# Splitting the first pair of expert weight tiles early, with the low parts on GpSimd, and reordering the statistics in the opening norms

A Trainium2 kernel in raw Bass, reviewed for correctness before it was run.

## The reference

~~~python
import numpy as np
import jax
import jax.numpy as jnp
def _softmax(x, axis=-1):
    return jax.nn.softmax(x, axis=axis)
def _gelu(x):
    return jax.nn.gelu(x, approximate=True)
def _silu(x):
    return jax.nn.silu(x)
def _sigmoid(x):
    return jax.nn.sigmoid(x)
def _layernorm(x, axis=-1, eps=1e-05):
    m = jnp.mean(x, axis=axis, keepdims=True)
    v = jnp.var(x, axis=axis, keepdims=True)
    return (x - m) / jnp.sqrt(v + eps)
def _scatter_add(tgt, idx, src, axis=0):
    return tgt.at[idx].add(src)
def _segment_sum(src, seg, n):
    return jax.ops.segment_sum(src, seg, n)
kernel_name = 'mk_cond_seq_d2_seqx_r2_1227d1'
def setup_inputs(seed: int=0):
    np.random.seed(seed)
    _w = jnp.asarray
    def _rec_inputs():
        import jax
        import jax.numpy as jnp
        _rk = jax.random.key(seed)
        x = -0.000125 + 0.9999 * jax.random.normal(jax.random.fold_in(_rk, 1), (16, 512, 512), jnp.float32)
        _lenS = 512 - jax.random.randint(jax.random.fold_in(_rk, 7), (16,), 0, max(1, 512 // 4) + 1, jnp.int32)
        _lenS2 = 512 - jax.random.randint(jax.random.fold_in(_rk, 8), (16,), 0, max(1, 512 // 4) + 1, jnp.int32)
        condB_t = jax.random.uniform(jax.random.fold_in(_rk, 11), (16,), jnp.float32, 0.0, 0.983423)
        itok_B_0_7 = jax.random.randint(jax.random.fold_in(_rk, 12), (16,), 0, 8, jnp.int32)
        return (x, condB_t, itok_B_0_7)
    x, condB_t, itok_B_0_7 = _rec_inputs()
    def _L0_cond_setup():
        import jax, jax.numpy as jnp
        import numpy as np
        import math
        B, S, D, E = (32, 512, 512, 128)
        def _layer_norm(x, gamma, beta, eps=1e-05):
            mean = jnp.mean(x, axis=(-2, -1), keepdims=True)
            var = jnp.mean(jnp.square(x - mean), axis=(-2, -1), keepdims=True)
            return (x - mean) * jax.lax.rsqrt(var + eps) * gamma + beta
        def _noise_encoding(t, channels):
            half = channels // 2
            freqs = jnp.exp(jnp.arange(half, dtype=jnp.float32) * (-math.log(10000.0) / (half - 1)))
            emb = 5000.0 * t[:, None] * freqs[None, :]
            return jnp.concatenate([jnp.sin(emb), jnp.cos(emb)], axis=1)
        key = jax.random.key(seed)
        ks = jax.random.split(key, 20)
        def lin(k, fan_in, shape):
            return jax.random.normal(k, shape, jnp.float32) / np.sqrt(fan_in)
        inp = {'x': jax.random.normal(ks[0], (B, S, D), jnp.float32), 't': jax.random.uniform(ks[1], (B,), jnp.float32), 'W1': lin(ks[2], E, (E, 4 * E)), 'b1': jnp.zeros((4 * E,), jnp.float32), 'W2': lin(ks[3], 4 * E, (4 * E, 4 * E)), 'b2': jnp.zeros((4 * E,), jnp.float32), 'Wsc': lin(ks[4], 4 * E, (4 * E, D)), 'bsc': jnp.zeros((D,), jnp.float32), 'Wsh': lin(ks[5], 4 * E, (4 * E, D)), 'bsh': jnp.zeros((D,), jnp.float32), 'gamma': jnp.ones((S, D), jnp.float32), 'beta': jnp.zeros((S, D), jnp.float32), 'W_in': lin(ks[6], D, (D, D)), 'b_in': jnp.zeros((D,), jnp.float32), 'W_out': lin(ks[7], D, (D, D)), 'b_out': jnp.zeros((D,), jnp.float32)}
        return inp
    _L0_cond_all = _L0_cond_setup()
    _L0_cond_in = {k: v for k, v in _L0_cond_all.items() if k in ('W1', 'b1', 'W2', 'b2', 'Wsc', 'bsc', 'Wsh', 'bsh', 'gamma', 'beta', 'W_in', 'b_in', 'W_out', 'b_out')}
    del _L0_cond_all
    def _L1_cond_setup():
        import jax, jax.numpy as jnp
        import numpy as np
        E, H, I = (8, 512, 2048)
        B, S = (4, 512)
        LN_EPS = 1e-12
        key = jax.random.key(seed)
        ks = jax.random.split(key, 8)
        x = jax.random.normal(ks[0], (B, S, H), dtype=jnp.float32)
        expert_idx = jax.random.randint(ks[1], (B,), 0, E, dtype=jnp.int64)
        Wi = jax.random.normal(ks[2], (E, H, I), dtype=jnp.float32) * 0.02
        bi = jnp.zeros((E, I), dtype=jnp.float32)
        Wo = jax.random.normal(ks[3], (E, I, H), dtype=jnp.float32) * 0.02
        bo = jnp.zeros((E, H), dtype=jnp.float32)
        gamma = jnp.ones((E, H), dtype=jnp.float32)
        beta = jnp.zeros((E, H), dtype=jnp.float32)
        return {'input_tensor': x, 'expert_idx': expert_idx, 'Wi': Wi, 'bi': bi, 'Wo': Wo, 'bo': bo, 'gamma': gamma, 'beta': beta}
    _L1_cond_all = _L1_cond_setup()
    _L1_cond_in = {k: v for k, v in _L1_cond_all.items() if k in ('Wi', 'bi', 'Wo', 'bo', 'gamma', 'beta')}
    del _L1_cond_all
    return {'x': x, 'condB_t': condB_t, 'itok_B_0_7': itok_B_0_7, 'L0_cond_W1': _L0_cond_in['W1'], 'L0_cond_b1': _L0_cond_in['b1'], 'L0_cond_W2': _L0_cond_in['W2'], 'L0_cond_b2': _L0_cond_in['b2'], 'L0_cond_Wsc': _L0_cond_in['Wsc'], 'L0_cond_bsc': _L0_cond_in['bsc'], 'L0_cond_Wsh': _L0_cond_in['Wsh'], 'L0_cond_bsh': _L0_cond_in['bsh'], 'L0_cond_gamma': _L0_cond_in['gamma'], 'L0_cond_beta': _L0_cond_in['beta'], 'L0_cond_W_in': _L0_cond_in['W_in'], 'L0_cond_b_in': _L0_cond_in['b_in'], 'L0_cond_W_out': _L0_cond_in['W_out'], 'L0_cond_b_out': _L0_cond_in['b_out'], 'L1_cond_Wi': _L1_cond_in['Wi'], 'L1_cond_bi': _L1_cond_in['bi'], 'L1_cond_Wo': _L1_cond_in['Wo'], 'L1_cond_bo': _L1_cond_in['bo'], 'L1_cond_gamma': _L1_cond_in['gamma'], 'L1_cond_beta': _L1_cond_in['beta']}
def reference(x, condB_t, itok_B_0_7, L0_cond_W1, L0_cond_b1, L0_cond_W2, L0_cond_b2, L0_cond_Wsc, L0_cond_bsc, L0_cond_Wsh, L0_cond_bsh, L0_cond_gamma, L0_cond_beta, L0_cond_W_in, L0_cond_b_in, L0_cond_W_out, L0_cond_b_out, L1_cond_Wi, L1_cond_bi, L1_cond_Wo, L1_cond_bo, L1_cond_gamma, L1_cond_beta):
    import jax
    import jax.numpy as jnp
    def _L0_cond_ref(x, t, W1, b1, W2, b2, Wsc, bsc, Wsh, bsh, gamma, beta, W_in, b_in, W_out, b_out):
        import jax, jax.numpy as jnp
        import numpy as np
        import math
        B, S, D, E = (32, 512, 512, 128)
        def _layer_norm(x, gamma, beta, eps=1e-05):
            mean = jnp.mean(x, axis=(-2, -1), keepdims=True)
            var = jnp.mean(jnp.square(x - mean), axis=(-2, -1), keepdims=True)
            return (x - mean) * jax.lax.rsqrt(var + eps) * gamma + beta
        def _noise_encoding(t, channels):
            half = channels // 2
            freqs = jnp.exp(jnp.arange(half, dtype=jnp.float32) * (-math.log(10000.0) / (half - 1)))
            emb = 5000.0 * t[:, None] * freqs[None, :]
            return jnp.concatenate([jnp.sin(emb), jnp.cos(emb)], axis=1)
        h = _noise_encoding(t, E)
        h = jax.nn.silu(h @ W1 + b1)
        h = h @ W2 + b2
        scale = (h @ Wsc + bsc)[:, None, :]
        shift = (h @ Wsh + bsh)[:, None, :]
        out = jax.nn.silu(scale * _layer_norm(x, gamma, beta) + shift)
        out = out @ W_in + b_in
        out = jax.nn.silu(scale * _layer_norm(out, gamma, beta) + shift)
        out = out @ W_out + b_out
        return out + x
    def _L1_cond_ref(input_tensor, expert_idx, Wi, bi, Wo, bo, gamma, beta):
        import jax, jax.numpy as jnp
        import numpy as np
        E, H, I = (8, 512, 2048)
        B, S = (4, 512)
        LN_EPS = 1e-12
        Wi_b = Wi[expert_idx]
        bi_b = bi[expert_idx]
        Wo_b = Wo[expert_idx]
        bo_b = bo[expert_idx]
        g_b = gamma[expert_idx]
        be_b = beta[expert_idx]
        h = jax.nn.gelu(jnp.einsum('bsh,bhi->bsi', input_tensor, Wi_b) + bi_b[:, None, :], approximate=False)
        o = jnp.einsum('bsi,bih->bsh', h, Wo_b) + bo_b[:, None, :]
        r = o + input_tensor
        mu = jnp.mean(r, axis=-1, keepdims=True)
        var = jnp.mean(jnp.square(r - mu), axis=-1, keepdims=True)
        y = (r - mu) * jax.lax.rsqrt(var + LN_EPS)
        return y * g_b[:, None, :] + be_b[:, None, :]
    x = _L0_cond_ref(x, condB_t, L0_cond_W1, L0_cond_b1, L0_cond_W2, L0_cond_b2, L0_cond_Wsc, L0_cond_bsc, L0_cond_Wsh, L0_cond_bsh, L0_cond_gamma, L0_cond_beta, L0_cond_W_in, L0_cond_b_in, L0_cond_W_out, L0_cond_b_out)
    x = _L1_cond_ref(x, itok_B_0_7, L1_cond_Wi, L1_cond_bi, L1_cond_Wo, L1_cond_bo, L1_cond_gamma, L1_cond_beta)
    return x
_drawn_inputs = setup_inputs
def setup_inputs(seed=0):
    import zlib
    import numpy as np
    out = dict(_drawn_inputs(seed))
    spreads = {'L0_cond_b1': (0.0, 0.1),
     'L0_cond_b2': (0.0, 0.1),
     'L0_cond_bsc': (0.0, 0.1),
     'L0_cond_bsh': (0.0, 0.1),
     'L0_cond_gamma': (1.0, 0.2),
     'L0_cond_beta': (0.0, 0.281),
     'L0_cond_b_in': (0.0, 0.1),
     'L0_cond_b_out': (0.0, 0.1),
     'L1_cond_bi': (0.0, 0.1),
     'L1_cond_bo': (0.0, 0.1),
     'L1_cond_gamma': (1.0, 0.2),
     'L1_cond_beta': (0.0, 0.1)}
    factors = {}
    for name, (base, spread) in spreads.items():
        noise = np.random.default_rng([zlib.crc32(name.encode()), seed]).standard_normal(out[name].shape)
        drawn = base * np.exp(spread * noise) if base else spread * noise
        out[name] = jnp.asarray(drawn.astype(out[name].dtype))
    for name, factor in factors.items():
        out[name] = (out[name] * factor).astype(out[name].dtype)
    return out
~~~

## The kernel before

This version passed the check below.

~~~python
from contextlib import ExitStack
import numpy as np
import concourse.bass as bass
from concourse import mybir
P = 128
F32 = mybir.dt.float32
F32R = mybir.dt.float32r
I32 = mybir.dt.int32
ACT = mybir.ActivationFunctionType
ALU = mybir.AluOpType
REDUCE_ADD = bass.bass_isa.ReduceOp.add
B, S, D = 16, 512, 512
EMB = 128
EXPERTS, HID = 8, 2048
DC = D // P
ST = S // P
HT = HID // P
STEPS = B * HT
PAIRS = STEPS // 2
LAG = 2
EPS_A = 1e-5
EPS_B = 1e-12
B1, B2, BSC, BSH, BIN, BOUT = (i * DC for i in range(6))
TURN_1 = 6.28125
TURN_2 = round((2 * np.pi - TURN_1) * 2**20) / 2**20
TURN_3 = float(2 * np.pi - TURN_1 - TURN_2)
ROUND = float(3 << 22)
PI_BELOW = 3.1415925
X_STATS, X_CENTRE, X_AFFINE, X_SILU, X_SPLIT, W_IN_AT = -3, -2, -1, 0, 1, 2
A_CENTRE, A_AFFINE, A_SILU, A_SPLIT, W_OUT_AT = 7, 8, 9, 10, 11
R_BIAS, R_EVAC, R_STATS, R_CENTRE, R_OUT = 0, 2, 6, 9, 11
TURN_AT = {2: (0, 1), 3: (1, 6), 4: (6, 11), 5: (11, 16)}
BLOCK = 32
QUADS = [(h, s) for h in range(P // BLOCK) for s in range(P // BLOCK)]
TURN = [0, 2, 1] + list(range(3, 2 * B))
H_BEFORE = {n: n - 1 for n in range(4, 2 * B)} | {1: 0, 3: 1}
def turn_of(b, which):
    return TURN[2 * b + which]
def block_a_due(k, at, tiles=1, first=2):
    for m in range(tiles):
        b, rest = divmod(k - at - m, HT)
        if rest == 0 and first <= b + 1 < B:
            yield b + 1, m
def last_norm_due(k, at):
    b, rest = divmod(k - at, HT)
    if rest == 0 and 0 <= b - 1 < B - 1:
        yield b - 1
def const_columns():
    half = EMB // 2
    step = np.float32(-np.log(10000.0) / (half - 1))
    freq = np.exp((np.arange(half, dtype=np.float32) * step).astype(np.float64)).astype(np.float32)
    turns = np.repeat(np.float32([0.0, 0.25]), half)
    radians = np.repeat(np.float32([0.0, np.pi / 2]), half)
    return np.stack([np.concatenate([freq, freq]), turns, radians], axis=1).astype(np.float32)
def build(nc, xT, t, itok, consts, small, W1, W2, Wsc, Wsh, gammaT, betaT, W_in, W_out,
          expert_w, expert_bi, expert_rows, y):
    ctx = ExitStack()
    with ctx:
        def sb(name, shape, dt=F32):
            return ctx.enter_context(nc.sbuf_tensor(name, shape, dt))
        def ps(name):
            return ctx.enter_context(nc.psum_tensor(name, [P, 512], F32))
        def sem(name):
            return ctx.enter_context(nc.semaphore(name))
        gamma_sb = sb("gamma_sb", [P, DC, S])
        beta_sb = sb("beta_sb", [P, DC, S])
        w_hi = [sb(f"w{n}_hi", [P, DC, D], F32R) for n in range(2)]
        w_lo = [sb(f"w{n}_lo", [P, DC, D], F32R) for n in range(2)]
        x_sb = [sb(f"x{n}", [P, DC, S]) for n in range(2)]
        work = sb("work", [P, DC, S])
        h_hi = sb("h_hi", [P, DC, S], F32R)
        h_lo = sb("h_lo", [P, DC, S], F32R)
        x2_hi = [sb(f"x2_hi{n}", [P, DC, S], F32R) for n in range(2)]
        x2_lo = [sb(f"x2_lo{n}", [P, DC, S], F32R) for n in range(2)]
        NSTAGE = 3
        stage = sb("stage", [P, NSTAGE, 2, 2, 512])
        NWI, NWO = 2, 3
        wi_hi = sb("wi_hi", [P, NWI, DC, P], F32R)
        wi_lo = sb("wi_lo", [P, NWI, DC, P], F32R)
        wo_hi = sb("wo_hi", [P, NWO, D], F32R)
        wo_lo = sb("wo_lo", [P, NWO, D], F32R)
        g_sb = sb("g_sb", [P, 2, S])
        NG = 3
        g_hi = sb("g_hi", [P, NG, S], F32R)
        g_lo = sb("g_lo", [P, NG, S], F32R)
        x2_turned = sb("x2_turned", [P, ST, D])
        r_sb = sb("r_sb", [P, ST, D])
        rows = sb("rows", [P, 3, D])
        bi_sb = sb("bi_sb", [P, 2, HT])
        cc = sb("cc", [P, 3])
        table_use = sb("table_use", [P, 1])
        small_sb = sb("small_sb", [P, 6 * DC])
        idx = sb("idx", [1, B], I32)
        t_sb = sb("t_sb", [P, B])
        enc = sb("enc", [P, 4, B])
        enc_sin = sb("enc_sin", [P, B])
        m1 = sb("m1", [P, DC, BLOCK])
        m2 = sb("m2", [P, DC, BLOCK])
        mlp_turned = [sb(f"mlp_turned{n}", [P, DC, BLOCK]) for n in range(3)]
        scale_sb = sb("scale_sb", [P, DC, B])
        shift_sb = sb("shift_sb", [P, DC, B])
        bn = sb("bn", [P, DC, 6])
        mv = sb("mv", [P, 2, 2])
        st_sum = sb("st_sum", [P, 2])
        st_tmp = sb("st_tmp", [P, 3])
        neg_mean_all = sb("neg_mean", [P, 4])
        rstd_all = sb("rstd", [P, 4])
        minus_half = sb("minus_half", [P, ST])
        bn_r = sb("bn_r", [P, ST, 6])
        mv_r = sb("mv_r", [P, ST, 2])
        ve_r = sb("ve_r", [P, ST])
        rstd_r = sb("rstd_r", [P, ST])
        w1_raw = g_sb[:, 0, :]
        w2_raw, wsc_raw, wsh_raw = (
            stage[:, n].rearrange("p a b n -> p (a b) n") for n in range(3))
        w_raw = [r_sb, x2_turned]
        out_acc = [ps(f"out_acc{n}") for n in range(ST)]
        hid_ps = [ps(f"hid_ps{n}") for n in range(2)]
        blk_ps = [ps(f"blk_ps{n}") for n in range(2)]
        ld_small, ld_t, ld_w1, ld_w2, ld_wsc, ld_wsh = (
            sem(f"ld_{n}") for n in ("small", "t", "w1", "w2", "wsc", "wsh"))
        ld_affine = [sem(f"ld_affine{c}") for c in range(DC)]
        ld_w_in = [sem(f"ld_w_in{c}") for c in range(DC)]
        ld_w_out = sem("ld_w_out")
        ld_x = [sem("ld_x0"), sem("ld_x1")]
        ld_stage = [sem(f"ld_stage{n}") for n in range(NSTAGE)]
        ld_bi = [sem("ld_bi0"), sem("ld_bi1")]
        ld_rows = sem("ld_rows")
        st_y = sem("st_y")
        s_enc = sem("s_enc")
        s_sin = sem("s_sin")
        s_mm1, s_mm2, s_mmsc, s_mmsh = (sem(f"s_mm{n}") for n in ("1", "2", "sc", "sh"))
        s_m1, s_m2, s_cond = sem("s_m1"), sem("s_m2"), sem("s_cond")
        s_pad = sem("s_pad")
        s_mturn = sem("s_mturn")
        s_whi, s_wlo = sem("s_whi"), sem("s_wlo")
        s_half = sem("s_half")
        s_bn = sem("s_bn")
        s_mv = sem("s_mv")
        s_pool = sem("s_pool")
        s_stat = sem("s_stat")
        s_cen, s_aff = sem("s_cen"), sem("s_aff")
        s_silu, s_hhi = sem("s_silu"), sem("s_hhi")
        s_hlo = sem("s_hlo")
        s_blk = sem("s_blk")
        s_a = sem("s_a")
        s_x2 = sem("s_x2")
        s_x2hi, s_x2lo = sem("s_x2hi"), sem("s_x2lo")
        s_wihi, s_wilo, s_wohi, s_wolo = (sem(f"s_{n}") for n in ("wihi", "wilo", "wohi", "wolo"))
        s_up = sem("s_up")
        s_gelu = sem("s_gelu")
        s_ghi, s_glo = sem("s_ghi"), sem("s_glo")
        s_down = sem("s_down")
        s_acc = sem("s_acc")
        s_turn = sem("s_turn")
        s_rbias = sem("s_rbias")
        s_r, s_rbn, s_rmv, s_rcen, s_rout = (sem(f"s_r{n}") for n in ("", "bn", "mv", "cen", "out"))
        s_rve, s_rstd = sem("s_rve"), sem("s_rstd")
        ticks = range(STEPS + LAG)
        def work_of(b, which):
            return r_sb if (b, which) == (1, 0) else work
        def neg_mean(b, which):
            return neg_mean_all[:, 2 * (b % 2) + which:2 * (b % 2) + which + 1]
        def rstd(b, which):
            return rstd_all[:, 2 * (b % 2) + which:2 * (b % 2) + which + 1]
        def a_of(b):
            return r_sb if b == 1 else work
        def h_of(b, which):
            return (x2_hi[1], x2_lo[1]) if (b, which) == (1, 0) else (h_hi, h_lo)
        def block_bank(b, which, m):
            if b == 0:
                return out_acc[m]
            if (b, which) == (1, 0):
                return (blk_ps + hid_ps)[m]
            return blk_ps[m % 2]
        block = ctx.enter_context(nc.Block())
        @block.sync
        def _(sp):
            chunked = "(c p) n -> p c n"
            sp.dma_start(t_sb[:, :], t.partition_broadcast(P)).then_inc(ld_t, 16)
            sp.dma_start(cc[:, :], consts).then_inc(ld_t, 16)
            sp.dma_start(w1_raw, W1).then_inc(ld_w1, 16)
            sp.dma_start(small_sb[:, :], small).then_inc(ld_small, 16)
            sp.dma_start(idx[:, :], itok.rearrange("(a b) -> a b", a=1)).then_inc(ld_small, 16)
            def load_whole(dst, src, done):
                sp.dma_start(dst[:, :, :], src.rearrange(chunked, p=P)).then_inc(done, 16)
            load_whole(w2_raw, W2, ld_w2)
            load_whole(x_sb[0], xT[0], ld_x[0])
            load_whole(wsc_raw, Wsc, ld_wsc)
            load_whole(wsh_raw, Wsh, ld_wsh)
            for c in range(DC):
                for dst, src, done in ((gamma_sb, gammaT, ld_affine), (beta_sb, betaT, ld_affine),
                                       (w_raw[0], W_in, ld_w_in)):
                    sp.dma_start(dst[:, c, :], src[c * P:(c + 1) * P, :]).then_inc(done[c], 16)
            load_whole(x_sb[1], xT[1], ld_x[1])
            load_whole(w_raw[1], W_out, ld_w_out)
            sp.wait_ge(ld_small, 32)
            def load_x(b):
                sp.wait_ge(s_turn, len(QUADS) * (b - 1))
                sp.dma_start(x_sb[b % 2][:, :, :], xT[b].rearrange(chunked, p=P)) \
                  .then_inc(ld_x[b % 2], 16)
            def load_pair(p, expert):
                slot = p % NSTAGE
                if p < NSTAGE:
                    sp.wait_ge((s_mm2, s_mmsc, s_mmsh)[p], 1)
                else:
                    sp.wait_ge(s_wolo, 2 * (p - NSTAGE) + 2)
                src = expert_w[bass.ds(expert, 1), p % (HT // 2)].rearrange("e p n -> p (e n)")
                sp.dma_start(stage[:, slot].rearrange("p a b n -> p (a b n)"), src) \
                  .then_inc(ld_stage[slot], 16)
            def load_bi(b, expert):
                if b >= 2:
                    sp.wait_ge(s_ghi, HT * (b - 1))
                sp.dma_start(bi_sb[:, b % 2, :], expert_bi[bass.ds(expert, 1)]
                             .rearrange("e p n -> p (e n)")).then_inc(ld_bi[b % 2], 16)
            def load_rows(b, expert):
                if b >= 1:
                    sp.wait_ge(s_rout, ST * b)
                sp.dma_start(rows[:, :, :].rearrange("p a n -> p (a n)"),
                             expert_rows[bass.ds(expert, 1), :].to_broadcast([P, 3 * D])) \
                  .then_inc(ld_rows, 16)
            def store_y(b):
                sp.wait_ge(s_rout, ST * (b + 1))
                sp.dma_start(y[b].rearrange("(s p) n -> p s n", p=P), r_sb[:, :, :]) \
                  .then_inc(st_y, 16)
            expert = sp.value_load(idx[0:1, 0:1], min_val=0, max_val=EXPERTS - 1)
            per = HT // 2
            load_bi(0, expert)
            for b in range(B):
                for j in range(per):
                    load_pair(per * b + j, expert)
                    if j == 0 and b >= 1:
                        if b >= 2:
                            store_y(b - 2)
                        load_rows(b - 1, row_expert)
                    if j == 4 and b + 2 < B:
                        load_x(b + 2)
                row_expert = expert
                if b + 1 < B:
                    expert = sp.value_load(idx[0:1, b + 1:b + 2], min_val=0, max_val=EXPERTS - 1)
                    load_bi(b + 1, expert)
            store_y(B - 2)
            load_rows(B - 1, row_expert)
            for s in range(ST):
                sp.wait_ge(s_rout, ST * (B - 1) + s + 1)
                sp.dma_start(y[B - 1, s * P:(s + 1) * P, :], r_sb[:, s, :]).then_inc(st_y, 16)
            sp.wait_ge(st_y, 16 * (B - 1 + ST))
        @block.tensor
        def _(pe):
            def layer(bank, src, w):
                for c in range(DC):
                    last = pe.matmul(bank[0:BLOCK, :], src[:, c, :], w[:, c, :],
                                     start=(c == 0), stop=(c == DC - 1))
                return last
            pe.wait_ge(ld_w1, 16)
            pe.wait_ge(s_sin, 1)
            for m in range(DC):
                last = pe.matmul(blk_ps[0][:, m * B:(m + 1) * B], w1_raw[:, m * P:(m + 1) * P],
                                 enc_sin[:, :], start=True, stop=True)
            last.then_inc(s_mm1, 1)
            pe.wait_ge(ld_w2, 16)
            pe.wait_ge(s_pad, 1)
            pe.wait_ge(s_m1, DC)
            layer(blk_ps[1], m1, w2_raw).then_inc(s_mm2, 1)
            pe.wait_ge(s_m2, 1)
            pe.wait_ge(ld_wsc, 16)
            layer(hid_ps[0], m2, wsc_raw).then_inc(s_mmsc, 1)
            pe.wait_ge(ld_wsh, 16)
            layer(hid_ps[1], m2, wsh_raw).then_inc(s_mmsh, 1)
            def three(dst, w, xs, start=False, stop=False):
                for i, (wp, xp) in enumerate(((0, 0), (0, 1), (1, 0))):
                    last = pe.matmul(dst, w[wp], xs[xp], start=start and i == 0, stop=stop and i == 2)
                return last
            def block_products(b, which, m, c):
                cols = slice(m * P, (m + 1) * P)
                hi, lo = h_of(b, which)
                return three(block_bank(b, which, m)[:, :],
                             (w_hi[which][:, c, cols], w_lo[which][:, c, cols]),
                             (hi[:, c, :], lo[:, c, :]), start=(c == 0), stop=(c == DC - 1))
            def first_block(b, which):
                if b == 1:
                    pe.wait_ge(s_cond, 2)
                order = [(m, c) for c in range(DC // 2) for m in range(DC)] + \
                        [(m, c) for m in range(DC) for c in range(DC // 2, DC)]
                for m, c in order:
                    if m == 0:
                        pe.wait_ge(s_wlo, DC * which + c + 1)
                        pe.wait_ge(s_hlo, DC * turn_of(b, which) + c + 1)
                    last = block_products(b, which, m, c)
                    if c == DC - 1:
                        last.then_inc(s_blk, 1)
            def block_tile(b, which, m):
                if m >= 2:
                    pe.wait_ge(s_x2 if which else s_a, DC * b + m - 1)
                elif which:
                    pe.wait_ge(s_a, DC * b + m + 3)
                else:
                    pe.wait_ge(s_x2, DC * (b - 1) + m + 3)
                for c in range(DC):
                    if m == 0:
                        pe.wait_ge(s_hlo, DC * turn_of(b, which) + c + 1)
                    last = block_products(b, which, m, c)
                last.then_inc(s_blk, 1)
            def up(k):
                b, i = divmod(k, HT)
                pe.wait_ge(s_wilo, k + 1)
                if k < 2:
                    pe.wait_ge(s_a, 2 * DC)
                else:
                    pe.wait_ge(s_ghi, k - 1)
                for c in range(DC):
                    if i == 0:
                        pe.wait_ge(s_x2lo, DC * b + c + 1)
                    last = three(hid_ps[k % 2][:, :], (wi_hi[:, k % NWI, c, :], wi_lo[:, k % NWI, c, :]),
                                 (x2_hi[b % 2][:, c, :], x2_lo[b % 2][:, c, :]),
                                 start=(c == 0), stop=(c == DC - 1))
                last.then_inc(s_up, 1)
            def down(k, tiles=range(ST)):
                b, i = divmod(k, HT)
                pe.wait_ge(s_wolo, k + 1)
                pe.wait_ge(s_glo, k + 1)
                for s in tiles:
                    if i == 0 and b >= 1:
                        pe.wait_ge(s_r, ST * (b - 1) + s + 1)
                    cols = slice(s * P, (s + 1) * P)
                    last = three(out_acc[s][:, :], (g_hi[:, k % NG, cols], g_lo[:, k % NG, cols]),
                                 (wo_hi[:, k % NWO, :], wo_lo[:, k % NWO, :]),
                                 start=(i == 0), stop=(i == HT - 1))
                    if i == HT - 1 and s < ST - 1:
                        last.then_inc(s_acc, 1)
                return last
            first_block(0, 0)
            first_block(1, 0)
            first_block(0, 1)
            for k in ticks:
                for b, m in block_a_due(k, W_IN_AT, DC):
                    block_tile(b, 0, m)
                for b, m in block_a_due(k, W_OUT_AT, DC, first=1):
                    block_tile(b, 1, m)
                if 0 <= k < STEPS:
                    up(k)
                if 0 <= k - LAG < STEPS - LAG:
                    down(k - LAG).then_inc(s_down, 1)
            for s in range(ST):
                for k in range(STEPS - LAG, STEPS):
                    last = down(k, [s])
            last.then_inc(s_down, LAG)
        @block.scalar
        def _(act):
            def copy(out, in_):
                return act.activation(out, in_, ACT.Copy)
            def load_table(function):
                act.activation(table_use[:, :], cc[:, 0:1], function)
            act.wait_ge(s_enc, 8)
            act.activation(enc_sin[:, :], enc[:, 3, :], ACT.Sin).then_inc(s_sin, 1)
            load_table(ACT.Silu)
            act.wait_ge(ld_small, 32)
            act.wait_ge(s_mm1, 1)
            for m in range(DC):
                act.activation(m1[:, m, 0:B], blk_ps[0][:, m * B:(m + 1) * B], ACT.Silu,
                               bias=small_sb[:, B1 + m:B1 + m + 1]).then_inc(s_m1, 1)
            def w_hi_part(n, c):
                act.wait_ge(ld_w_out if n else ld_w_in[c], 16)
                copy(w_hi[n][:, c, :], w_raw[n][:, c, :]).then_inc(s_whi, 1)
            def wi_hi_part(k):
                slot = k // 2 % NSTAGE
                act.wait_ge(ld_stage[slot], 16 * (k // 2 // NSTAGE + 1))
                if k >= NWI:
                    act.wait_ge(s_up, k - NWI + 1)
                copy(wi_hi[:, k % NWI].rearrange("p c n -> p (c n)"), stage[:, slot, k % 2, 0, :]) \
                    .then_inc(s_wihi, 1)
            def wo_hi_part(k):
                slot = k // 2 % NSTAGE
                if k >= NWO:
                    act.wait_ge(s_down, k - NWO + 1)
                copy(wo_hi[:, k % NWO, :], stage[:, slot, k % 2, 1, :]).then_inc(s_wohi, 1)
            def gelu(k):
                b, i = divmod(k, HT)
                if i == 0:
                    act.wait_ge(ld_bi[b % 2], 16 * (b // 2 + 1))
                act.wait_ge(s_up, k + 1)
                if k >= 2:
                    act.wait_ge(s_glo, k - 1)
                act.activation(g_sb[:, k % 2, :], hid_ps[k % 2][:, :], ACT.Gelu,
                               bias=bi_sb[:, b % 2, i:i + 1]).then_inc(s_gelu, 1)
                if k >= NG:
                    act.wait_ge(s_down, k - NG + 1)
                act.activation(g_hi[:, k % NG, :], hid_ps[k % 2][:, :], ACT.Gelu,
                               bias=bi_sb[:, b % 2, i:i + 1]).then_inc(s_ghi, 1)
            def silu(b, which, c):
                at = work_of(b, which)[:, c, :]
                act.wait_ge(s_aff, DC * turn_of(b, which) + c + 1)
                act.activation(at, at, ACT.Silu, scale=scale_sb[:, c, b:b + 1],
                               bias=shift_sb[:, c, b:b + 1]).then_inc(s_silu, 1)
            def h_hi_part(b, which, c):
                n = 2 * b + which
                if n in H_BEFORE:
                    act.wait_ge(s_blk, DC * (TURN[H_BEFORE[n]] + 1))
                act.wait_ge(s_silu, DC * turn_of(b, which) + c + 1)
                copy(h_of(b, which)[0][:, c, :], work_of(b, which)[:, c, :]).then_inc(s_hhi, 1)
            def a_evac(b, m):
                act.wait_ge(s_blk, DC * turn_of(b, 0) + m + 1)
                act.activation(a_of(b)[:, m, :], block_bank(b, 0, m)[:, :], ACT.Identity,
                               bias=small_sb[:, BIN + m:BIN + m + 1]).then_inc(s_a, 1)
            def x2_hi_part(b, m):
                if m == 0 and b >= 2:
                    act.wait_ge(s_up, HT * (b - 1))
                act.wait_ge(s_x2, DC * b + m + 1)
                copy(x2_hi[b % 2][:, m, :], x_sb[b % 2][:, m, :]).then_inc(s_x2hi, 1)
            def norm_end(b, which, chunks=range(DC)):
                for c in chunks:
                    silu(b, which, c)
                    h_hi_part(b, which, c)
            for c in range(DC - 1):
                w_hi_part(0, c)
            act.wait_ge(s_cond, 2)
            norm_end(0, 0, [0])
            w_hi_part(0, DC - 1)
            norm_end(0, 0, range(1, DC))
            for c in range(DC):
                w_hi_part(1, c)
            norm_end(1, 0, range(DC // 2))
            for m in range(DC):
                a_evac(0, m)
            norm_end(1, 0, range(DC // 2, DC))
            for k in range(NWI):
                wi_hi_part(k)
            norm_end(0, 1)
            for m in range(DC):
                a_evac(1, m)
            for m in range(DC):
                x2_hi_part(0, m)
            load_table(ACT.Gelu)
            for k in ticks:
                if 0 <= k - 1 < STEPS:
                    gelu(k - 1)
                if NWI <= k + 1 < STEPS:
                    wi_hi_part(k + 1)
                if 0 <= k < STEPS:
                    wo_hi_part(k)
                for b, m in block_a_due(k, W_OUT_AT, DC, first=1):
                    x2_hi_part(b, m)
                for which, (silu_at, split_at) in enumerate(((X_SILU, X_SPLIT), (A_SILU, A_SPLIT))):
                    for b, _ in block_a_due(k, silu_at, first=2 - which):
                        for c in range(DC):
                            silu(b, which, c)
                    for b, _ in block_a_due(k, split_at, first=2 - which):
                        for c in range(DC):
                            h_hi_part(b, which, c)
                for b, m in block_a_due(k, W_IN_AT, DC):
                    a_evac(b, m)
        @block.vector
        def _(dve):
            def lo_part(out, full, hi):
                return dve.tensor_tensor(out, full, hi.bitcast(F32), ALU.subtract)
            def stats(b, which, m):
                turn = turn_of(b, which)
                if which == 0:
                    dve.wait_ge(ld_x[b % 2], 16 * (b // 2 + 1))
                else:
                    dve.wait_ge(s_a, DC * b + m + 1)
                if turn >= 1:
                    dve.wait_ge(s_mv, turn)
                src = a_of(b) if which else x_sb[b % 2]
                dve.bn_stats(bn[:, m, :], src[:, m, :]).then_inc(s_bn, 1)
                if m == DC - 1:
                    dve.wait_ge(s_bn, DC * (turn + 1))
                    dve.bn_aggr(mv[:, which, :], bn[:, :, :]).then_inc(s_mv, 1)
            def centre(b, which, c):
                dve.wait_ge(s_stat, turn_of(b, which) + 1)
                if (b, which) == (0, 0):
                    dve.wait_ge(ld_affine[c], 32)
                elif (b, which) == (1, 0):
                    dve.wait_ge(s_wlo, DC)
                else:
                    dve.wait_ge(s_hlo, DC * turn_of(b, which))
                src = a_of(b) if which else x_sb[b % 2]
                dve.scalar_tensor_tensor(out=work_of(b, which)[:, c, :], in0=src[:, c, :],
                                         scalar=neg_mean(b, which),
                                         in1=gamma_sb[:, c, :], op0=ALU.add, op1=ALU.mult) \
                   .then_inc(s_cen, 1)
            def affine(b, which, c):
                at = work_of(b, which)[:, c, :]
                dve.wait_ge(s_cen, DC * turn_of(b, which) + c + 1)
                dve.scalar_tensor_tensor(out=at, in0=at, scalar=rstd(b, which),
                                         in1=beta_sb[:, c, :], op0=ALU.mult, op1=ALU.add) \
                   .then_inc(s_aff, 1)
            def h_lo_part(b, which, c):
                hi, lo = h_of(b, which)
                dve.wait_ge(s_hhi, DC * turn_of(b, which) + c + 1)
                lo_part(lo[:, c, :], work_of(b, which)[:, c, :], hi[:, c, :]).then_inc(s_hlo, 1)
            def x2_evac(b, m):
                dve.wait_ge(s_blk, DC * turn_of(b, 1) + m + 1)
                xm = x_sb[b % 2][:, m, :]
                bank = block_bank(b, 1, m)
                dve.scalar_tensor_tensor(out=xm, in0=bank[:, :],
                                         scalar=small_sb[:, BOUT + m:BOUT + m + 1], in1=xm,
                                         op0=ALU.add, op1=ALU.add).then_inc(s_x2, 1)
            def x2_lo_part(b, m):
                dve.wait_ge(s_x2hi, DC * b + m + 1)
                lo_part(x2_lo[b % 2][:, m, :], x_sb[b % 2][:, m, :], x2_hi[b % 2][:, m, :]) \
                    .then_inc(s_x2lo, 1)
            def turn(b, q):
                h, s = QUADS[q]
                if q == 0 and b >= 1:
                    dve.wait_ge(s_r, ST * b)
                quad = lambda t, n: t[BLOCK * n:BLOCK * (n + 1)]
                src = quad(x_sb[b % 2], h).rearrange("p c (t q j) -> p c t q j", q=P // BLOCK, j=BLOCK)
                dst = quad(x2_turned, s).rearrange("p t (c q j) -> p c t q j", q=P // BLOCK, j=BLOCK)
                dve.transpose(dst[:, :, :, h, :], src[:, :, :, s, :]).then_inc(s_turn, 1)
            def r_bias(b, s):
                dve.wait_ge(ld_rows, 16 * (b + 1))
                dve.wait_ge(s_turn, len(QUADS) * (b + 1))
                dve.tensor_tensor(x2_turned[:, s, :], x2_turned[:, s, :], rows[:, 0, :], ALU.add) \
                   .then_inc(s_rbias, 1)
            def gelu_lo_part(k):
                dve.wait_ge(s_ghi, k + 1)
                lo_part(g_lo[:, k % NG, :], g_sb[:, k % 2, :], g_hi[:, k % NG, :]).then_inc(s_glo, 1)
            def wi_lo_part(k):
                dve.wait_ge(s_wihi, k + 1)
                lo_part(wi_lo[:, k % NWI].rearrange("p c n -> p (c n)"),
                        stage[:, k // 2 % NSTAGE, k % 2, 0, :],
                        wi_hi[:, k % NWI].rearrange("p c n -> p (c n)")).then_inc(s_wilo, 1)
            def wo_lo_part(k):
                dve.wait_ge(s_wohi, k + 1)
                lo_part(wo_lo[:, k % NWO, :], stage[:, k // 2 % NSTAGE, k % 2, 1, :],
                        wo_hi[:, k % NWO, :]).then_inc(s_wolo, 1)
            def r_evac(b, s):
                if b >= 1:
                    dve.wait_ge(st_y, 16 * b)
                dve.wait_ge(s_rbias, ST * b + s + 1)
                if s < ST - 1:
                    dve.wait_ge(s_acc, (ST - 1) * b + s + 1)
                else:
                    dve.wait_ge(s_down, HT * (b + 1))
                dve.tensor_tensor(r_sb[:, s, :], out_acc[s][:, :], x2_turned[:, s, :], ALU.add) \
                   .then_inc(s_r, 1)
            def r_stats(b, s):
                dve.wait_ge(s_r, ST * b + s + 1)
                dve.bn_stats(bn_r[:, s, :], r_sb[:, s, :]).then_inc(s_rbn, 1)
            def r_mean_var(b, s):
                dve.wait_ge(s_rbn, ST * b + s + 1)
                dve.bn_aggr(mv_r[:, s, :], bn_r[:, s, :]).then_inc(s_rmv, 1)
            def r_centre(b, s):
                dve.wait_ge(s_rmv, ST * b + s + 1)
                dve.scalar_tensor_tensor(out=r_sb[:, s, :], in0=r_sb[:, s, :],
                                         scalar=mv_r[:, s, 0:1], in1=rows[:, 1, :],
                                         op0=ALU.subtract, op1=ALU.mult).then_inc(s_rcen, 1)
            def r_out(b, s):
                dve.wait_ge(s_rstd, ST * b + s + 1 if b == B - 1 else ST * (b + 1))
                dve.wait_ge(s_rcen, ST * b + s + 1)
                dve.scalar_tensor_tensor(out=r_sb[:, s, :], in0=r_sb[:, s, :],
                                         scalar=rstd_r[:, s:s + 1], in1=rows[:, 2, :],
                                         op0=ALU.mult, op1=ALU.add).then_inc(s_rout, 1)
            dve.memset(minus_half[:, :], -0.5).then_inc(s_half, 1)
            dve.wait_ge(ld_t, 32)
            ang, tmp, turns, red = (enc[:, n, :] for n in range(4))
            dve.tensor_scalar(ang, t_sb[:, :], 5000.0, cc[:, 0:1], ALU.mult, ALU.mult).then_inc(s_enc, 1)
            dve.wait_ge(s_enc, 1)
            dve.tensor_scalar(tmp, ang, float(1 / (2 * np.pi)), cc[:, 1:2], ALU.mult, ALU.add) \
               .then_inc(s_enc, 1)
            dve.wait_ge(s_enc, 2)
            dve.tensor_scalar(turns, tmp, ROUND, ROUND, ALU.add, ALU.subtract).then_inc(s_enc, 1)
            for n, (part, src) in enumerate(((TURN_1, ang), (TURN_2, red), (TURN_3, red))):
                dve.wait_ge(s_enc, 3 + n)
                dve.scalar_tensor_tensor(out=red, in0=turns, scalar=-part, in1=src,
                                         op0=ALU.mult, op1=ALU.add).then_inc(s_enc, 1)
            dve.wait_ge(s_enc, 6)
            dve.tensor_scalar(tmp, red, cc[:, 2:3], PI_BELOW, ALU.add, ALU.min).then_inc(s_enc, 1)
            dve.wait_ge(s_enc, 7)
            dve.tensor_scalar(red, tmp, -PI_BELOW, None, ALU.max).then_inc(s_enc, 1)
            def layer_out(n, bank, done, out, bias_col):
                dve.wait_ge(done, 1)
                cols = out.shape[2]
                src = bank[0:BLOCK, :].rearrange("p (m q j) -> p m q j", q=P // BLOCK, j=BLOCK)
                for q in range(P // BLOCK):
                    dve.transpose(mlp_turned[n][BLOCK * q:BLOCK * (q + 1), :, :], src[:, :, q, :]) \
                       .then_inc(s_mturn, 1)
                dve.wait_ge(s_mturn, P // BLOCK * (n + 1))
                bias = small_sb[:, bias_col:bias_col + DC].unsqueeze(2).to_broadcast([P, DC, cols])
                return dve.tensor_tensor(out[:, :, :], mlp_turned[n][:, :, 0:cols], bias, ALU.add)
            def norm_middle(b, which, first=0, then=None):
                for c in range(DC + 1):
                    if first <= c < DC:
                        centre(b, which, c)
                        affine(b, which, c)
                    if c >= 1:
                        h_lo_part(b, which, c - 1)
                    if then is not None and c == DC // 2:
                        for m in range(DC):
                            stats(*then, m)
            for m in range(DC):
                stats(0, 0, m)
            dve.wait_ge(ld_small, 32)
            layer_out(0, blk_ps[1], s_mm2, m2, B2).then_inc(s_m2, 1)
            layer_out(1, hid_ps[0], s_mmsc, scale_sb, BSC).then_inc(s_cond, 1)
            centre(0, 0, 0)
            affine(0, 0, 0)
            layer_out(2, hid_ps[1], s_mmsh, shift_sb, BSH).then_inc(s_cond, 1)
            norm_middle(0, 0, first=1, then=(1, 0))
            norm_middle(1, 0, then=(0, 1))
            for k in range(NWI):
                wi_lo_part(k)
            norm_middle(0, 1)
            for m in range(DC):
                stats(1, 1, m)
            for m in range(DC):
                x2_evac(0, m)
                if m >= 1:
                    x2_lo_part(0, m - 1)
            x2_lo_part(0, DC - 1)
            for k in ticks:
                for b in last_norm_due(k, R_EVAC):
                    for s in range(ST):
                        r_evac(b, s)
                if 0 <= k - 1 < STEPS:
                    gelu_lo_part(k - 1)
                if NWI <= k + 1 < STEPS:
                    wi_lo_part(k + 1)
                if 0 <= k < STEPS:
                    wo_lo_part(k)
                for b, m in block_a_due(k, W_OUT_AT, DC, first=1):
                    x2_evac(b, m)
                    x2_lo_part(b, m)
                for b, _ in block_a_due(k, X_STATS):
                    for m in range(DC):
                        stats(b, 0, m)
                for which, (centre_at, affine_at, split_at) in enumerate(
                        ((X_CENTRE, X_AFFINE, X_SPLIT), (A_CENTRE, A_AFFINE, A_SPLIT))):
                    for stage_at, stage_of in ((centre_at, centre), (affine_at, affine),
                                               (split_at, h_lo_part)):
                        for b, _ in block_a_due(k, stage_at, first=2 - which):
                            for c in range(DC):
                                stage_of(b, which, c)
                for b, m in block_a_due(k, W_IN_AT, DC):
                    stats(b, 1, m)
                if 0 <= k < STEPS and k % HT in TURN_AT:
                    for q in range(*TURN_AT[k % HT]):
                        turn(k // HT, q)
                for stage_at, stages in ((R_BIAS, (r_bias,)), (R_STATS, (r_stats, r_mean_var)),
                                         (R_CENTRE, (r_centre,)), (R_OUT, (r_out,))):
                    for b in last_norm_due(k, stage_at):
                        for stage_of in stages:
                            for s in range(ST):
                                stage_of(b, s)
                if k == STEPS - 1:
                    for s in range(ST):
                        r_bias(B - 1, s)
            for i in range(ST + 2):
                if i < ST:
                    r_evac(B - 1, i)
                    r_stats(B - 1, i)
                    r_mean_var(B - 1, i)
                if 1 <= i <= ST:
                    r_centre(B - 1, i - 1)
                if i >= 2:
                    r_out(B - 1, i - 2)
        @block.gpsimd
        def _(pool):
            done = 0
            def link(instruction):
                nonlocal done
                done += 1
                instruction.then_inc(s_pool, 1)
                pool.wait_ge(s_pool, done)
            def norm_stats(b, which):
                mean_p, var_p = mv[:, which, 0:1], mv[:, which, 1:2]
                total, dev, q, ve = st_sum[:, 0:1], st_tmp[:, 0:1], st_tmp[:, 1:2], st_tmp[:, 2:3]
                pool.wait_ge(s_mv, turn_of(b, which) + 1)
                link(pool.partition_all_reduce(total, mean_p, P, REDUCE_ADD))
                link(pool.tensor_scalar(neg_mean(b, which), total, -1.0 / P, 0.0,
                                        ALU.mult, ALU.add))
                link(pool.tensor_tensor(dev, mean_p, neg_mean(b, which), ALU.add))
                link(pool.tensor_tensor(q, dev, dev, ALU.mult))
                link(pool.tensor_tensor(dev, q, var_p, ALU.add))
                link(pool.partition_all_reduce(st_sum[:, 1:2], dev, P, REDUCE_ADD))
                link(pool.tensor_scalar(ve, st_sum[:, 1:2], 1.0 / P, EPS_A, ALU.mult, ALU.add))
                pool.tensor_tensor(rstd(b, which), ve, minus_half[:, 0:1], ALU.pow) \
                    .then_inc(s_stat, 1)
            def row_stats(b, s, n=1):
                pool.wait_ge(s_rmv, ST * b + s + n)
                pool.tensor_scalar(ve_r[:, s:s + n], mv_r[:, s:s + n, 1], 1.0, EPS_B, ALU.mult, ALU.add) \
                    .then_inc(s_rve, n)
                pool.wait_ge(s_rve, ST * b + s + n)
                pool.tensor_tensor(rstd_r[:, s:s + n], ve_r[:, s:s + n], minus_half[:, 0:n], ALU.pow) \
                    .then_inc(s_rstd, n)
            def w_lo_part(n, c):
                pool.wait_ge(s_whi, DC * n + c + 1)
                pool.tensor_tensor(w_lo[n][:, c, :], w_raw[n][:, c, :],
                                   w_hi[n][:, c, :].bitcast(F32), ALU.subtract).then_inc(s_wlo, 1)
            pool.memset(m1[:, :, B:], 0.0).then_inc(s_pad, 1)
            pool.wait_ge(s_half, 1)
            norm_stats(0, 0)
            for c in range(DC):
                w_lo_part(0, c)
            norm_stats(1, 0)
            for c in range(DC):
                w_lo_part(1, c)
            norm_stats(0, 1)
            norm_stats(1, 1)
            for k in ticks:
                for b, _ in block_a_due(k, X_STATS):
                    norm_stats(b, 0)
                for b, _ in block_a_due(k, A_CENTRE):
                    norm_stats(b, 1)
                for b in last_norm_due(k, R_STATS):
                    row_stats(b, 0, ST)
            for s in range(ST):
                row_stats(B - 1, s)
def pack_experts(Wi, Wo):
    wi = Wi.reshape(EXPERTS, DC, P, HT, P).transpose(0, 3, 2, 1, 4).reshape(EXPERTS, HT, P, D)
    wo = Wo.reshape(EXPERTS, HT, P, D)
    both = np.concatenate([wi, wo], axis=3).reshape(EXPERTS, HT // 2, 2, P, 2 * D)
    return np.ascontiguousarray(both.transpose(0, 1, 3, 2, 4).reshape(EXPERTS, HT // 2, P, 4 * D))
def kernel(**inputs):
    import concourse.bacc as bacc
    from concourse.bass_utils import run_bass_kernel_spmd
    a = {name: np.asarray(value) for name, value in inputs.items()}
    A = {name[8:]: value for name, value in a.items() if name.startswith("L0_cond_")}
    E = {name[8:]: value for name, value in a.items() if name.startswith("L1_cond_")}
    def columns(v):
        return v.reshape(-1, P).T
    arrays = {
        "xT": a["x"].transpose(0, 2, 1),
        "t": a["condB_t"],
        "itok": a["itok_B_0_7"],
        "consts": const_columns(),
        "small": np.concatenate([columns(A[n]) for n in ("b1", "b2", "bsc", "bsh", "b_in", "b_out")],
                                axis=1),
        "W1": A["W1"], "W2": A["W2"], "Wsc": A["Wsc"], "Wsh": A["Wsh"],
        "gammaT": A["gamma"].T, "betaT": A["beta"].T,
        "W_in": A["W_in"], "W_out": A["W_out"],
        "expert_w": pack_experts(E["Wi"], E["Wo"]),
        "expert_bi": E["bi"].reshape(EXPERTS, HT, P).transpose(0, 2, 1),
        "expert_rows": np.concatenate([E["bo"], E["gamma"], E["beta"]], axis=1),
    }
    arrays = {f"in_{name}": np.ascontiguousarray(value) for name, value in arrays.items()}
    nc = bacc.Bacc("TRN2", target_bir_lowering=False, num_devices=1)
    args = {name[3:]: nc.dram_tensor(name, value.shape, mybir.dt.from_np(value.dtype),
                                     kind="ExternalInput").ap() for name, value in arrays.items()}
    args["y"] = nc.dram_tensor("out_y", (B, S, D), F32, kind="ExternalOutput").ap()
    build(nc, **args)
    result = run_bass_kernel_spmd(nc, [arrays], core_ids=[0])
    return result.results[0]["out_y"]
~~~

## The change

The change takes the Wo part of the hi/lo split of the first two expert weight tiles out of the first steps of the main loop. ScalarE now rounds both the Wi and Wo tiles for steps 0 and 1 in the prologue, and GpSimd computes their low parts after the statistics of the second norm of block 0, which leaves VectorE free for the norms. VectorE takes over the low parts from step 2, joining the two shared semaphores at that point. In the opening norms, the next norm's statistics are issued after the last centre and affine chunk.

~~~diff
--- before.py
+++ after.py
@@ -16,8 +16,9 @@
 ST = S // P
 HT = HID // P
 STEPS = B * HT
 PAIRS = STEPS // 2
+FIRST_PAIR = 2
 LAG = 2
 EPS_A = 1e-5
 EPS_B = 1e-12
 B1, B2, BSC, BSH, BIN, BOUT = (i * DC for i in range(6))
@@ -422,10 +423,11 @@
             norm_end(1, 0, range(DC // 2))
             for m in range(DC):
                 a_evac(0, m)
             norm_end(1, 0, range(DC // 2, DC))
-            for k in range(NWI):
+            for k in range(FIRST_PAIR):
                 wi_hi_part(k)
+                wo_hi_part(k)
             norm_end(0, 1)
             for m in range(DC):
                 a_evac(1, m)
             for m in range(DC):
@@ -433,11 +435,11 @@
             load_table(ACT.Gelu)
             for k in ticks:
                 if 0 <= k - 1 < STEPS:
                     gelu(k - 1)
-                if NWI <= k + 1 < STEPS:
+                if FIRST_PAIR <= k + 1 < STEPS:
                     wi_hi_part(k + 1)
-                if 0 <= k < STEPS:
+                if FIRST_PAIR <= k < STEPS:
                     wo_hi_part(k)
                 for b, m in block_a_due(k, W_OUT_AT, DC, first=1):
                     x2_hi_part(b, m)
                 for which, (silu_at, split_at) in enumerate(((X_SILU, X_SPLIT), (A_SILU, A_SPLIT))):
@@ -517,13 +519,17 @@
                 dve.wait_ge(s_ghi, k + 1)
                 lo_part(g_lo[:, k % NG, :], g_sb[:, k % 2, :], g_hi[:, k % NG, :]).then_inc(s_glo, 1)
             def wi_lo_part(k):
                 dve.wait_ge(s_wihi, k + 1)
+                if k == FIRST_PAIR:
+                    dve.wait_ge(s_wilo, k)
                 lo_part(wi_lo[:, k % NWI].rearrange("p c n -> p (c n)"),
                         stage[:, k // 2 % NSTAGE, k % 2, 0, :],
                         wi_hi[:, k % NWI].rearrange("p c n -> p (c n)")).then_inc(s_wilo, 1)
             def wo_lo_part(k):
                 dve.wait_ge(s_wohi, k + 1)
+                if k == FIRST_PAIR:
+                    dve.wait_ge(s_wolo, k)
                 lo_part(wo_lo[:, k % NWO, :], stage[:, k // 2 % NSTAGE, k % 2, 1, :],
                         wo_hi[:, k % NWO, :]).then_inc(s_wolo, 1)
             def r_evac(b, s):
                 if b >= 1:
@@ -583,13 +589,13 @@
                 for c in range(DC + 1):
                     if first <= c < DC:
                         centre(b, which, c)
                         affine(b, which, c)
+                    if then is not None and c == DC - 1:
+                        for m in range(DC):
+                            stats(*then, m)
                     if c >= 1:
                         h_lo_part(b, which, c - 1)
-                    if then is not None and c == DC // 2:
-                        for m in range(DC):
-                            stats(*then, m)
             for m in range(DC):
                 stats(0, 0, m)
             dve.wait_ge(ld_small, 32)
             layer_out(0, blk_ps[1], s_mm2, m2, B2).then_inc(s_m2, 1)
@@ -598,10 +604,8 @@
             affine(0, 0, 0)
             layer_out(2, hid_ps[1], s_mmsh, shift_sb, BSH).then_inc(s_cond, 1)
             norm_middle(0, 0, first=1, then=(1, 0))
             norm_middle(1, 0, then=(0, 1))
-            for k in range(NWI):
-                wi_lo_part(k)
             norm_middle(0, 1)
             for m in range(DC):
                 stats(1, 1, m)
             for m in range(DC):
@@ -614,11 +618,11 @@
                     for s in range(ST):
                         r_evac(b, s)
                 if 0 <= k - 1 < STEPS:
                     gelu_lo_part(k - 1)
-                if NWI <= k + 1 < STEPS:
+                if FIRST_PAIR <= k + 1 < STEPS:
                     wi_lo_part(k + 1)
-                if 0 <= k < STEPS:
+                if FIRST_PAIR <= k < STEPS:
                     wo_lo_part(k)
                 for b, m in block_a_due(k, W_OUT_AT, DC, first=1):
                     x2_evac(b, m)
                     x2_lo_part(b, m)
@@ -683,12 +687,13 @@
                     .then_inc(s_rve, n)
                 pool.wait_ge(s_rve, ST * b + s + n)
                 pool.tensor_tensor(rstd_r[:, s:s + n], ve_r[:, s:s + n], minus_half[:, 0:n], ALU.pow) \
                     .then_inc(s_rstd, n)
+            def lo_part(out, full, hi):
+                return pool.tensor_tensor(out, full, hi.bitcast(F32), ALU.subtract)
             def w_lo_part(n, c):
                 pool.wait_ge(s_whi, DC * n + c + 1)
-                pool.tensor_tensor(w_lo[n][:, c, :], w_raw[n][:, c, :],
-                                   w_hi[n][:, c, :].bitcast(F32), ALU.subtract).then_inc(s_wlo, 1)
+                lo_part(w_lo[n][:, c, :], w_raw[n][:, c, :], w_hi[n][:, c, :]).then_inc(s_wlo, 1)
             pool.memset(m1[:, :, B:], 0.0).then_inc(s_pad, 1)
             pool.wait_ge(s_half, 1)
             norm_stats(0, 0)
             for c in range(DC):
@@ -696,8 +701,16 @@
             norm_stats(1, 0)
             for c in range(DC):
                 w_lo_part(1, c)
             norm_stats(0, 1)
+            for k in range(FIRST_PAIR):
+                pool.wait_ge(s_wihi, k + 1)
+                lo_part(wi_lo[:, k % NWI].rearrange("p c n -> p (c n)"),
+                        stage[:, 0, k, 0, :],
+                        wi_hi[:, k % NWI].rearrange("p c n -> p (c n)")).then_inc(s_wilo, 1)
+                pool.wait_ge(s_wohi, k + 1)
+                lo_part(wo_lo[:, k % NWO, :], stage[:, 0, k, 1, :], wo_hi[:, k % NWO, :]) \
+                    .then_inc(s_wolo, 1)
             norm_stats(1, 1)
             for k in ticks:
                 for b, _ in block_a_due(k, X_STATS):
                     norm_stats(b, 0)
~~~

## The check

The check is the build for the chip, then a run in the instruction-level simulator with its race detector on. The run must end, and the outputs must be finite and agree with the reference within bounds. The ways it can end:

A. it passes
B. a data race: two accesses to the same memory (SBUF, PSUM or DRAM) that nothing orders, a PSUM bank conflict among them
C. a semaphore race: a wait that different increments can meet, or an increment or clear that is not ordered with a wait and can change what the wait sees
D. deadlock or hang: instructions wait on each other for ever, whether the build finds the cycle, the simulator stops, or the run times out
E. NaN or inf turns up in an output or on the way
F. wrong values: finite, but they differ from the reference by more than the check allows
G. a read of memory that was never written or still holds another tile's data, or an access out of bounds
H. the build refuses the kernel: no space, an operand or instruction that the hardware rules do not allow, or a check of the builder such as low-precision accumulation
I. the chip stops the program with an error

## The review, before the run

**Shared semaphores `s_wilo` and `s_wolo` (least trusted place).** Both now have two producers.
- Pool makes increments 1 and 2 of each. VectorE makes 3 onward.
- VectorE's first `wi_lo_part` is k=2 at tick 1 and its first `wo_lo_part` is k=2 at tick 2. Both hit `if k == FIRST_PAIR` and wait for value 2 before issuing.
- VectorE's third increment therefore cannot overtake Pool's second. PE's `wait_ge(s_wilo, k + 1)` and `wait_ge(s_wolo, k + 1)` can each be met in only one way.
- Totals are unchanged: k=0,1 in the prologue and 2..STEPS-1 in the ticks, for both hi and lo parts.

**Stage slot 0.**
- `load_pair(3)` now starts earlier, on `s_wolo >= 2`.
- Pool's order is wi_lo(0), wo_lo(0), wi_lo(1), wo_lo(1), so the second `s_wolo` increment follows all four Pool reads. This needs wi_lo(1) to have finished when wo_lo(1) completes. Each Q7 core runs its share in order and completion needs all eight, so it holds.
- ACT's reads come first: wo_lo(1) waited for `s_wohi >= 2`, and wo_hi(1) is ACT's last slot-0 copy.
- `ld_stage[0]` cannot reach 32 before ACT's waits for 16.
- `wo_hi_part` has no load wait of its own, but `wi_hi_part(k)` runs just before it on ACT and has one. Pool gets the DMA ordering through `s_wihi`.

**Reuse of the weight slots.**
- wi_hi(2) overwrites slot 0 after `s_up >= 1`. up(0) waited for `s_wilo >= 1`, so Pool's read of `wi_hi` and write of `wi_lo` are done. VectorE's wi_lo(2) follows through `s_wihi >= 3`.
- wo has three slots. wo_hi(3) waits for `s_down >= 1`, and down(0) waited for `s_wolo >= 1`. wo_hi(0..2) touch fresh slots.

**Ordering formerly carried by VectorE's increments.**
- down(0) overwrites `out_acc`, which `x2_evac(0, m)` reads. VectorE's wo_lo(0) used to imply that read was over.
- PE still has it: up(0) waits for `s_x2lo` up to 4, each `x2_lo_part` follows its `x2_evac`, and down(0) also waits for `s_glo >= 1`.
- `hid_ps` is covered by `s_a >= 8` and `s_cond`.
- `load_x(2)` has its own `s_turn` wait.
- `turn(0, q)` writes `x2_turned`, which held W_out. PE's `s_wlo` waits up to 8, then `s_blk` into `x2_evac`, order it after the ACT and Pool reads.

**Moved statistics.**
- Only chunk 3's centre and affine change sides with the stats. h_lo(1) still precedes the stats and h_lo(2) still follows.
- In `norm_middle(1, 0, then=(0, 1))`, stats(0,1) waits for `s_a` 1..4. ACT's a_evac(0, m) needs only silu and h_hi of (1,0) chunks 0 and 1, plus `s_blk`. PE's first block needs the (0,0) h_lo parts, already done. There is no cycle.
- `bn` reuse keeps its `s_mv >= turn` wait. `mv[:, 0]` is rewritten only after centre(0,0) saw `s_stat >= 1`. The order of `s_cen`, `s_aff`, `s_hlo` and `s_mv` is unchanged: (0,0), (1,0), (0,1).

**Pool and deadlock.**
- Pool's new waits follow norm_stats(0,1), so `s_stat = 3` is out before Pool can block. ACT produces `s_wihi` and `s_wohi` before norm_end(0,1).
- norm_stats(1,1) comes after and needs stats(1,1), which depends on a_evac(1, m). No engine needs the Pool low parts to reach that point.

**Operands and numerics.**
- `stage[:, 0, k, 0, :]`, the rearranged `wi_hi` and `wo_hi[:, k % NWO, :]` are all [128, 512] in SBUF.
- The F32R output and F32 bitcast match the existing `w_lo_part` on Pool. No PSUM operand reaches GpSimd.
- The arithmetic is the same subtraction.
- ScalarE's early copies use Copy, which the Trainium skill page "ScalarE: Activation LUTs" lists among the filler functions of every table set.

Chances: A 93%, B 2.5%, C 2%, D 1%, E 0.2%, F 0.5%, G 0.3%, H 0.4%, I 0.1%.

Forecast: A

## The result

The version passed the check.

## Which parts matter

Each of these was run through the same check:

- the change without its part at lines 521 to 526 (from `lo_part(wi_lo[:, k % NWI].rearrange("p c n -> p (c n)"),`) of the kernel before: failed with a semaphore race ("SemaphoreRace: DVE (I-14060) increments semaphore 153:s_wilo from 2 to 3 and is not ordered after PE (I-1458)'s wait for it >= 2, which can be met by Pool (I-18393) (incremented it to 2) and also by this update: on hardware the wait may pass after either.")
- the change without its part at lines 687 to 700 (from `def w_lo_part(n, c):`) of the kernel before: deadlocked ("DeadlockException: Deadlock detected! / simulate(): machine quiescent with 20 timeline(s) still parked — deadlock: /   core 0 I-10480: parked on SemWait { wait: SyncWait { sync_type: semaphore, id: 156, ant_name: Some("s_up"), wait_mode: sem_ge_imm, wait_value: Some(1), wait_reg: None }, receive_overhead_ns: 8 }")

## Why

**Two producers on `s_wilo` and `s_wolo`.** GpSimd now makes increments 1 and 2 of each semaphore, and VectorE makes the rest from k = 2. Before the change, VectorE made all of them in program order.

The added joins keep the order. `wi_lo_part` has `if k == FIRST_PAIR: dve.wait_ge(s_wilo, k)`, and `wo_lo_part` has the same wait on `s_wolo`. VectorE cannot make increment 3 until it has seen value 2.

The run without lines 521 to 526 decides this. That part holds both joins, and the run failed with a `SemaphoreRace` on `s_wilo`. The wait for 2 on PE can only be `up(1)`, from `pe.wait_ge(s_wilo, k + 1)`. The VectorE step from 2 to 3 is `wi_lo_part(2)`, its first on that semaphore.

The code shows why nothing else orders them:
- `wi_lo_part(2)` waits for `s_wihi` 3.
- `wi_hi_part(2)` on ScalarE waits for `s_up` 1.
- `up(0)` waited for only `s_wilo` 1.

So VectorE was tied to GpSimd's first increment, not its second.

**The `s_wolo` join.** The message names only `s_wilo`, and no run drops the second join alone. By the code it is needed too. At tick 2, `gelu_lo_part(1)` ties VectorE to `up(1)` and so to the second `s_wilo`. GpSimd's `wo_lo` for k = 1 comes after that increment. Without the join, a wait for `s_wolo` 2 could be met by VectorE. One such wait is the one that lets `load_pair(3)` overwrite stage slot 0.

**The producer itself.** VectorE no longer makes the low parts for steps 0 and 1, so GpSimd must supply them. The run without lines 687 to 700 lost the GpSimd loop and deadlocked, with a printed wait on `s_up` for 1. In code order:
- PE reaches `up(0)` in tick 0 and waits there for `s_wilo` 1, before its own `s_up` increment.
- ScalarE reaches `gelu(0)` in tick 1, its first wait for `s_up` 1.
- VectorE in tick 1 meets `gelu_lo_part(0)`, before `wi_lo_part(2)`, and needs `gelu(0)`.

ScalarE and VectorE therefore wait, directly or through each other, on PE. PE waits on an increment whose maker was taken out. The increments of `s_wilo` that remain are VectorE's from `wi_lo_part(2)` on, and they stand behind these waits. The cause is the missing producer. The message prints only the `s_up` wait; PE's place is read from the code.

**Stage slot 0.** `load_pair(3)` waits for `s_wolo` 2. GpSimd's loop ends each k with the `wo_lo` subtraction, so that value follows all four GpSimd reads. Swapping the two halves of the loop body would leave the read for `wi_lo` of k = 1 behind the signal (not run).

**Weight slots.** `wi_hi_part(2)` waits for `s_up` 1, and `up(0)` had waited for GpSimd's first `s_wilo`. `wo` has three slots, so `wo_hi_part` for k = 0 and 1 needs no wait for a free slot; `wi_hi_part` just before it has waited for the load. `wo_hi_part(3)` waits for `s_down` 1.

**`out_acc`.** VectorE's `wo_lo_part(0)` once implied that `x2_evac(0, m)` was done. PE still learns this from `pe.wait_ge(s_x2lo, DC * b + c + 1)` in `up(0)`.

**Moved statistics.** They now follow the fourth centre and affine and come before `h_lo_part` of chunk 2. `stats(0, 1)` needs `a_evac(0, m)`. ScalarE reaches that after (1, 0) chunks 0 and 1 only, so there is no cycle. `dve.wait_ge(s_mv, turn)` still guards `bn`.

**Not settled.** No run isolates the moved statistics, the early `wo_hi_part` or the GpSimd loop order. Nothing shown measures whether the kernel became faster.

## On a chip

By the Trainium skill's "GPSIMD Engine Reference", consecutive GpSimd instructions are not a barrier between its cores. The new subtractions stay within each core's own partitions, and an instruction completes only when all eight cores are done, so the signals should hold, but no chip run is shown. By "SBUF — State Buffer", VectorE instructions with two SBUF inputs contend with GpSimd instructions that read SBUF, so the time saved is open.

## The review in hindsight

The forecast was right. The deciding step was to number the increments by producer: "Pool makes increments 1 and 2 of each. VectorE makes 3 onward." It then found the wait for 2 in front of VectorE's first increment. The run without the joins confirms that this place could fail, and the run without the GpSimd part agrees with the count of totals.

One thing was left thin. The review showed that the joins suffice, but not that they were needed. It named the links under the reuse of the weight slots, but did not draw from them that `wi_lo_part(2)` is otherwise ordered after `up(0)` and not after `up(1)`, and so after GpSimd's first increment and not its second. That would have foretold the race reported when they were left out.

The look at what VectorE's old increments implied, such as the end of the `out_acc` reads, was a useful check, because a moved producer can silently drop such orders. No step of the review is contradicted by the runs.

## What to carry to other kernels

When part of a semaphore's increments moves to another engine, number the increments by producer and find the wait that keeps the later producer behind the earlier one's last increment. Being tied to an earlier increment is not enough: here the run without the joins was a semaphore race even though the reported step was from 2 to 3, as intended. When loops on some engines start later, check that the skipped increments are still made somewhere, since the run without the GpSimd part deadlocked.
